# A change to a kernel

A Trainium2 kernel in Tile for eight cores. Each change is traced through the code before it is run; then its result is given, and at the end why.

## The inputs

From the reference program:

~~~python
kernel_name = 'mk_xattn_ffn_d1_seqx_r4_3297f5'
~~~

The reference program's inputs, by name, type and shape, before any split over the cores:

~~~text
x: bfloat16 [32, 256, 256]
ctx_1024: bfloat16 [32, 77, 256]
L0_xattn_Wq: bfloat16 [256, 256]
L0_xattn_bq: bfloat16 [256]
L0_xattn_Wk: bfloat16 [256, 256]
L0_xattn_bk: bfloat16 [256]
L0_xattn_Wv: bfloat16 [256, 256]
L0_xattn_bv: bfloat16 [256]
L0_xattn_Wo: bfloat16 [256, 256]
L0_xattn_bo: bfloat16 [256]
L0_ffn_w1_w: bfloat16 [1024, 256]
L0_ffn_w1_s: bfloat16 [1024]
L0_ffn_w2_w: bfloat16 [1024, 256]
L0_ffn_w2_s: bfloat16 [1024]
L0_ffn_h1_w: bfloat16 [1024, 1024]
L0_ffn_h1_s: bfloat16 [1024]
L0_ffn_h2_w: bfloat16 [1024, 1024]
L0_ffn_h2_s: bfloat16 [1024]
L0_ffn_w3_w: bfloat16 [256, 1024]
L0_ffn_w3_s: bfloat16 [256]
~~~

## The kernel

This version passes the check below.

~~~python
from concourse import mybir
import concourse.bass as bass
AF = mybir.ActivationFunctionType
ALU = mybir.AluOpType
BF = mybir.dt.bfloat16
F32 = mybir.dt.float32
I32 = mybir.dt.int32
AX = mybir.AxisListType
ALL = ("core_a", "core_b", "hbm")
P = 128
NB = 4
CUT = 4
TK = 77
H = 8
NEG = -1.0e30
EPS = 1e-5
SCALE = 32.0 ** -0.5
def input_shard_spec():
    return {
        "x": (ALL, None, None),
        "ctx_1024": (ALL, None, None),
        "L0_ffn_w1_w": (ALL, None),
        "L0_ffn_w1_s": (ALL,),
        "L0_ffn_w2_w": (ALL, None),
        "L0_ffn_w2_s": (ALL,),
        "L0_ffn_h1_w": (ALL, None),
        "L0_ffn_h1_s": (ALL,),
        "L0_ffn_h2_w": (ALL, None),
        "L0_ffn_h2_s": (ALL,),
        "L0_ffn_w3_w": (None, ALL),
    }
def _run(g, n=None):
    while n is None or n > 0:
        if next(g, "end") == "end":
            return
        if n is not None:
            n -= 1
def kernel(tc, ins, outs):
    nc = tc.nc
    out = outs[0]
    x_in = ins["x"]
    ctx_in = ins["ctx_1024"]
    NT = 2 * NB
    with (
        tc.sbuf_pool(name="const", bufs=1) as cp,
        tc.sbuf_pool(name="work", bufs=2) as wp,
        tc.psum_pool(name="psf", bufs=4) as psf,
        tc.psum_pool(name="pss", bufs=2) as pss,
        tc.psum_pool(name="pst", bufs=2) as pst,
    ):
        ENG = mybir.EngineType
        order = tc.manual_schedule(engines={ENG.PE, ENG.Activation, ENG.DVE, ENG.Pool})
        order.__enter__()
        nc.scalar.preload_act_table_set("natural_log_exp_and_others")
        xs = cp.tile([P, NB, 2, 256], BF, name="xs")
        cx = cp.tile([TK, NB, 256], BF, name="cx")
        wn = {n: cp.tile([P, 2, 256], BF, name="n_" + n) for n in ("Wq", "Wk", "Wv", "Wo")}
        bias = cp.tile([P, 2, 2], BF, name="bias")
        bo = cp.tile([P, 256], BF, name="bo")
        bv = cp.tile([TK, 256], BF, name="bv")
        sc = cp.tile([P, 6], BF, name="sc")
        wnat = cp.tile([P, 2560], BF, name="wnat")
        w3nat = cp.tile([P, 2, P], BF, name="w3nat")
        offs = {"w1": (0, 256), "w2": (256, 256), "h1": (512, 1024), "h2": (1536, 1024)}
        wz = cp.tile([P, 512], BF, name="wz")
        nc.vector.memset(wz[:], 0.0)
        def warm(n, w=512):
            ps = psf.tile([P, 512], F32, name="pz", tag="f")
            for _ in range(n):
                nc.tensor.matmul(ps[:, 0:w], wz[:, 0:P], wz[:, 0:w], start=True, stop=True)
        blk = cp.tile([P, 4, TK], BF, name="blk")
        ident = cp.tile([P, P], BF, name="ident")
        nc.vector.memset(ident[:], 1.0)
        nc.vector.memset(blk[:], 1.0)
        nc.gpsimd.affine_select(out=ident[:], in_=ident[:], pattern=[[-1, P]], compare_op=ALU.is_equal,
                                fill=0.0, base=0, channel_multiplier=1)
        def ldw(e, n):
            e.dma_start(out=wn[n][:], in_=ins["L0_xattn_" + n].rearrange("(t p) d -> p t d", p=P))
        def ldf(e, n):
            o, w = offs[n]
            e.dma_start(out=wnat[:, o:o + w], in_=ins[f"L0_ffn_{n}_w"][:])
        def lds(e, n):
            i = list(offs).index(n)
            e.dma_start(out=sc[:, i:i + 1], in_=ins[f"L0_ffn_{n}_s"].rearrange("(p o) -> p o", o=1))
        nc.sync.dma_start(out=xs[:, 0], in_=x_in[0].rearrange("(t p) d -> p t d", p=P))
        ldw(nc.scalar, "Wk")
        nc.sync.dma_start(out=cx[:], in_=ctx_in.rearrange("b k d -> k b d"))
        ldw(nc.scalar, "Wq")
        ldf(nc.sync, "w1")
        ldf(nc.sync, "w2")
        lds(nc.sync, "w1")
        lds(nc.sync, "w2")
        ldf(nc.sync, "h1")
        ldw(nc.sync, "Wv")
        ldw(nc.sync, "Wo")
        ldf(nc.sync, "h2")
        nc.sync.dma_start(out=w3nat[:], in_=ins["L0_ffn_w3_w"].rearrange("(t p) i -> p t i", p=P))
        nc.sync.dma_start(out=sc[:, 4:6], in_=ins["L0_ffn_w3_s"].rearrange("(t p) -> p t", p=P))
        nc.sync.dma_start(out=xs[:, 1:NB], in_=x_in[1:NB].rearrange("b (t p) d -> p b t d", p=P))
        for i, n in enumerate(("bk", "bq")):
            nc.gpsimd.dma_start(out=bias[:, i], in_=ins["L0_xattn_" + n].rearrange("(t p) -> p t", p=P))
        lds(nc.gpsimd, "h1")
        lds(nc.gpsimd, "h2")
        nc.gpsimd.affine_select(out=blk[:], in_=blk[:], pattern=[[-32, 4], [0, TK]], compare_op=ALU.is_ge,
                                fill=0.0, base=0, channel_multiplier=1)
        nc.gpsimd.affine_select(out=blk[:], in_=blk[:], pattern=[[32, 4], [0, TK]], compare_op=ALU.is_ge,
                                fill=0.0, base=31, channel_multiplier=-1)
        nc.gpsimd.dma_start(out=bv[:], in_=ins["L0_xattn_bv"][:].partition_broadcast(TK))
        nc.gpsimd.dma_start(out=bo[:], in_=ins["L0_xattn_bo"][:].partition_broadcast(P))
        w12a = cp.tile([P, 8, 4, P], BF, name="w12a")
        h1a = cp.tile([P, 8, 8, P], BF, name="h1a")
        h2a = cp.tile([P, 8, 8, P], BF, name="h2a")
        w3a = cp.tile([P, 8, 256], BF, name="w3a")
        oall = cp.tile([P, NT, 8, 256], BF, name="oall")
        groups = [list(range(8))]
        NSEND = 5 + CUT
        coll_cm = tc.collective(replica_groups=groups, shared_outs=[w12a[:], h1a[:], h2a[:], w3a[:], oall[:]],
                                sems=4 + NSEND)
        coll = coll_cm.__enter__()
        kflat = cp.tile([P, NB, 8 * TK], BF, name="kblk")
        kblk = kflat[:].rearrange("p b (m j k) -> p b m j k", m=2, j=4)
        mask = cp.tile([P, 4, TK], BF, name="mask")
        nc.vector.memset(mask[:], 0.0)
        vext = cp.tile([TK, NB, H, 33], BF, name="vext")
        nc.vector.memset(vext[:, :, :, 32:33], 1.0)
        epst = cp.tile([P, 1], F32, name="epst")
        nc.vector.memset(epst[:], EPS)
        biasf = cp.tile([P, 2, 2], F32, name="biasf")
        def ln_rstd(srcs, act):
            return ln_fin(ln_stats(srcs), len(srcs), act)
        def ln_raw(src):
            st = wp.tile([P, 6], F32, name="st", bufs=4)
            nc.vector.bn_stats(out=st[:], in_=src)
            return st
        def ln_aggr(raws):
            mv = wp.tile([P, len(raws), 2], F32, name=f"mv{len(raws)}", bufs=4)
            for i, st in enumerate(raws):
                nc.vector.bn_aggr(out=mv[:, i], in_=st[:])
            return mv
        def ln_stats(srcs):
            return ln_aggr([ln_raw(s_) for s_ in srcs])
        def ln_fin(mv, n, act):
            y = wp.tile([P, n], I32, name=f"y{n}", bufs=4)
            yf = y[:].bitcast(F32)
            a = wp.tile([P, n], F32, name=f"a{n}", bufs=4)[:]
            if act:
                nc.scalar.activation(out=a, in_=mv[:, :, 1], func=AF.Ln, bias=epst[:])
                nc.scalar.activation(out=yf, in_=a, func=AF.Exp, scale=-0.5)
            else:
                e = nc.gpsimd
                v = wp.tile([P, n], F32, name=f"v{n}", bufs=4)[:]
                e.tensor_scalar(out=v, in0=mv[:, :, 1], scalar1=EPS, scalar2=None, op0=ALU.add)
                e.tensor_scalar(out=y[:], in0=v.bitcast(I32), scalar1=-0.5, scalar2=1597463007.0,
                                op0=ALU.mult, op1=ALU.add)
                for _ in range(2):
                    e.tensor_tensor(out=a, in0=yf, in1=yf, op=ALU.mult)
                    e.tensor_tensor(out=a, in0=a, in1=v, op=ALU.mult)
                    e.tensor_scalar(out=a, in0=a, scalar1=-0.5, scalar2=1.5, op0=ALU.mult, op1=ALU.add)
                    e.tensor_tensor(out=yf, in0=a, in1=yf, op=ALU.mult)
            return mv, yf
        def ln_apply(dst, src, mvy, i, e=None):
            mv, yf = mvy
            return (e or nc.vector).tensor_scalar(out=dst, in0=src, scalar1=mv[:, i, 0:1], scalar2=yf[:, i:i + 1],
                                    op0=ALU.subtract, op1=ALU.mult)
        def evac(e, dst, src):
            if e is nc.scalar:
                nc.scalar.copy(out=dst, in_=src)
            else:
                return nc.vector.tensor_copy(out=dst, in_=src)
        def transp2(dst, src, eng, early=True):
            ps = pst.tile([P, 2, P], BF, name="pT", tag="t") if early else pss.tile([P, 2, P], BF, name="pTs", tag="S")
            for k in range(2):
                nc.tensor.transpose(ps[:, k], src[:, k * P:(k + 1) * P], ident[:])
            return evac(eng, dst, ps[:])
        wT = {n: cp.tile([P, 2, 256], BF, name="t_" + n) for n in wn}
        wt_ps = {}
        def wtrans(n, ev=True):
            ps = psf.tile([P, 2, 256], BF, name="pWT", tag="f")
            for t in range(2):
                for k in range(2):
                    nc.tensor.transpose(ps[:, k, t * P:(t + 1) * P], wn[n][:, t, k * P:(k + 1) * P], ident[:])
            wt_ps[n] = ps
            if ev:
                wt_evac(n)
        def wt_evac(n):
            nc.scalar.copy(out=wT[n][:], in_=wt_ps[n][:])
        cT = cp.tile([P, 2, NB, TK], BF, name="cT")
        def ctx_T(b0, n):
            pc = psf.tile([P, 2, NB, 80], BF, name="pc", tag="f")
            for i in range(n):
                for k in range(2):
                    nc.tensor.transpose(pc[:, k, i, 0:TK], cx[:, b0 + i, k * P:(k + 1) * P], ident[0:TK, 0:TK])
            return pc
        def ctx_ev(pc, b0, n, eng):
            evac(eng, cT[:, :, b0:b0 + n], pc[:, :, 0:n, 0:TK])
        def kproj_mm(b0, n):
            pk = psf.tile([P, 2, n, TK], F32, name="pk", tag="f")
            for m in range(2):
                for k in range(2):
                    nc.tensor.matmul(pk[:, m], wT["Wk"][:, k, m * P:(m + 1) * P], cT[:, k, b0:b0 + n],
                                     start=k == 0, stop=k == 1)
            return pk
        def kproj_ev(pk, b0, b, m):
            nc.vector.scalar_tensor_tensor(
                out=kblk[:, b, m], in0=pk[:, m, b - b0].unsqueeze(1).to_broadcast([P, 4, TK]),
                scalar=biasf[:, 0, m:m + 1], in1=blk[:], op0=ALU.add, op1=ALU.mult)
        def vproj_mm(b):
            pv = psf.tile([TK, 256], F32, name="pv", tag="f")
            for k in range(2):
                nc.tensor.matmul(pv[:], cT[:, k, b], wT["Wv"][:, k], start=k == 0, stop=k == 1)
            return pv
        def vproj_ev(pv, b):
            nc.vector.tensor_tensor(
                out=vext[:, b, :, 0:32], in0=pv[:].rearrange("p (h d) -> p h d", d=32),
                in1=bv[:].rearrange("p (h d) -> p h d", d=32), op=ALU.add)
        def vproj(b):
            vproj_ev(vproj_mm(b), b)
        xb = cp.tile([P, NT, 256], F32, name="xb")
        x1s, xT1s = {}, {}
        def resid(e, ts):
            for t in ts:
                e.tensor_tensor(out=xb[:, t], in0=xs[:, t // 2, t % 2], in1=bo[:], op=ALU.add)
        def s_xhat(st, t, mvy, i, e=None):
            st["xh"] = wp.tile([P, 256], BF, name="xh", bufs=3)
            ln_apply(st["xh"][:], xs[:, t // 2, t % 2], mvy, i, e)
        def s_xT(st, t, eng=None):
            st["xT"] = wp.tile([P, 2, P], BF, name="xT", bufs=3)
            transp2(st["xT"][:], st["xh"], eng or nc.vector, t < 2)
        def s_q(st, t):
            pq = pst.tile([P, 2, P], F32, name="pq", tag="t") if t < 2 else pss.tile([P, 2, P], F32, name="pqs", tag="S")
            for m in range(2):
                for k in range(2):
                    nc.tensor.matmul(pq[:, m], wT["Wq"][:, k, m * P:(m + 1) * P], st["xT"][:, k],
                                     start=k == 0, stop=k == 1)
            st["qT"] = wp.tile([P, 2, P], BF, name="qT", bufs=3)
            nc.vector.tensor_tensor(out=st["qT"][:], in0=pq[:],
                                    in1=biasf[:, 1].unsqueeze(2).to_broadcast([P, 2, P]), op=ALU.add)
        def s_S(st, t, m):
            b = t // 2
            if m == 0:
                st["Sm"] = wp.tile([P, H, TK], BF, name="Sm", bufs=3)
                st["Pm"] = wp.tile([P, H, TK], BF, name="Pm", bufs=3)
            S = pss.tile([P, 4, TK], F32, name="S", tag="S")
            hs = slice(4 * m, 4 * m + 4)
            pe_mask = t == 0
            if pe_mask:
                nc.tensor.matmul(S[:], ident[:], mask[:], start=True, stop=False)
            nc.tensor.matmul(S[:], st["qT"][:, m], kflat[:, b, 4 * TK * m:4 * TK * (m + 1)], start=not pe_mask, stop=True)
            if t % 2 == 0 and not pe_mask:
                nc.vector.tensor_tensor(out=S[:], in0=S[:], in1=mask[:], op=ALU.add)
            st["S", m] = S
        def s_mx(st, m):
            st["mx", m] = wp.tile([P, 4, 1], F32, name="mx", bufs=4)
            nc.vector.tensor_reduce(out=st["mx", m][:, :, 0], in_=st["S", m][:], axis=AX.X, op=ALU.max)
        def s_sub(st, m):
            nc.vector.tensor_tensor(out=st["Sm"][:, 4 * m:4 * m + 4], in0=st["S", m][:],
                                    in1=st["mx", m][:].to_broadcast([P, 4, TK]), op=ALU.subtract)
        def s_exp(st, h0, h1):
            nc.scalar.activation(out=st["Pm"][:, h0:h1], in_=st["Sm"][:, h0:h1], func=AF.Exp, scale=SCALE)
        def s_PT(st, t, m, eng=None):
            if m == 0:
                st["PT"] = wp.tile([TK, H, P], BF, name="PT", bufs=3)
            hs = slice(4 * m, 4 * m + 4)
            pP = pst.tile([TK, 4, P], BF, name="pP", tag="t")
            for h in range(4):
                nc.tensor.transpose(pP[:, h], st["Pm"][:, 4 * m + h], ident[:])
            evac(eng or nc.vector, st["PT"][:, hs], pP[:])
        def s_PV(st, t):
            s_PV1(st, t)
            s_PV2(st)
        def s_PV1(st, t):
            pO = pst.tile([P, H, 33], F32, name="pO", tag="t")
            for h in range(H):
                nc.tensor.matmul(pO[:, h], st["PT"][:, h], vext[:, t // 2, h], start=True, stop=True)
            st["pO"] = pO
        def s_PV2(st):
            pO = st["pO"]
            rz = wp.tile([P, H, 1], F32, name="rz", bufs=3)
            nc.vector.reciprocal(out=rz[:], in_=pO[:, :, 32:33])
            st["O"] = wp.tile([P, H, 32], BF, name="O", bufs=3)
            nc.vector.tensor_tensor(out=st["O"][:], in0=pO[:, :, 0:32], in1=rz[:].to_broadcast([P, H, 32]), op=ALU.mult)
        def s_OT(st, t):
            st["OT"] = wp.tile([P, 2, P], BF, name="OT", bufs=3)
            transp2(st["OT"][:], st["O"][:].rearrange("p h d -> p (h d)"), nc.scalar)
        def s_Wo(st, t):
            py = pst.tile([P, 256], F32, name="py", tag="t")
            for k in range(2):
                nc.tensor.matmul(py[:], st["OT"][:, k], wT["Wo"][:, k], start=k == 0, stop=k == 1)
            st["py"] = py
        def s_x1(st, t):
            x1s[t] = wp.tile([P, 256], F32, name="x1", bufs=6)
            nc.vector.tensor_tensor(out=x1s[t][:], in0=st["py"][:], in1=xb[:, t], op=ALU.add)
        def s_x1hat(st, t, mvy, i):
            st["xh1"] = wp.tile([P, 256], BF, name="xh1", bufs=3)
            return ln_apply(st["xh1"][:], x1s[t][:], mvy, i)
        def ln_in(ts):
            return ln_fin(ln_stats([xs[:, t // 2, t % 2] for t in ts]), len(ts), False)
        sts = [{} for _ in range(NT)]
        cur = {}
        def f_in(ts, by_tanh=False):
            N = len(ts) * P
            G = 512 // N
            xT1 = xT1s[ts]
            hT = wp.tile([P, 8, N], BF, name="hT", tag="hg", bufs=6)
            cur[ts] = hT
            for mp in range(8 // G):
                p1 = psf.tile([P, G, N], F32, name="p1", tag="f")
                p2 = psf.tile([P, G, N], F32, name="p2", tag="f")
                th = wp.tile([P, G, N], BF, name="th", tag="th", bufs=3)
                cuts = [(0, G)] if mp < 8 // G - 1 else [(0, G // 2), (G // 2, G)]
                for pp, w0 in ((p1, 0), (p2, 2)):
                    for i in range(G):
                        for k in range(2):
                            nc.tensor.matmul(pp[:, i], w12a[:, G * mp + i, w0 + k], xT1[:, k], start=k == 0, stop=k == 1)
                    if w0 == 0:
                        for c0, c1 in cuts:
                            nc.scalar.activation(out=th[:, c0:c1], in_=p1[:, c0:c1], func=AF.Tanh if by_tanh else AF.Silu,
                                                 scale=0.5 if by_tanh else 1.0)
                        yield
                if by_tanh:
                    u = wp.tile([P, G, N], F32, name="u", tag="u", bufs=2)
                    nc.vector.scalar_tensor_tensor(out=u[:], in0=th[:], scalar=1.0, in1=p1[:], op0=ALU.add, op1=ALU.mult)
                    nc.vector.scalar_tensor_tensor(out=hT[:, G * mp:G * mp + G], in0=u[:], scalar=0.5, in1=p2[:],
                                                   op0=ALU.mult, op1=ALU.mult)
                else:
                    for c0, c1 in cuts:
                        nc.vector.tensor_tensor(out=hT[:, G * mp + c0:G * mp + c1], in0=th[:, c0:c1], in1=p2[:, c0:c1],
                                                op=ALU.mult)
                yield
        def f_hid(ts, wa):
            N = len(ts) * P
            G = 512 // N
            src = cur[ts]
            g = wp.tile([P, 8, N], BF, name="g", tag="hg", bufs=6)
            for mp in range(8 // G):
                p1 = psf.tile([P, G, N], F32, name="p1", tag="f")
                for i in range(G):
                    for k in range(8):
                        nc.tensor.matmul(p1[:, i], wa[:, G * mp + i, k], src[:, k], start=k == 0, stop=k == 7)
                        if (i * 8 + k + 1) * N % 1024 == 0 and (i, k) != (G - 1, 7):
                            yield
                cuts = [(0, G)] if mp < 8 // G - 1 or len(ts) > 1 else [(0, G // 2), (G // 2, G)]
                for c0, c1 in cuts:
                    nc.scalar.activation(out=g[:, G * mp + c0:G * mp + c1], in_=p1[:, c0:c1], func=AF.Gelu)
                yield
            cur[ts] = g
        sem_i = [4]
        ov = out.rearrange("(r q) t d -> r q t d", r=8).rearrange("r q (t p) d -> (q t) p r d", p=P)
        def f_out(ts):
            n = len(ts)
            ob = wp.tile([P, n, 256], BF, name=f"ob{n}")
            p3 = psf.tile([P, 2, 256], F32, name="p3", tag="f")
            src = cur[ts]
            for i, t in enumerate(ts):
                for k in range(8):
                    nc.tensor.matmul(p3[:, i], src[:, k, i * P:(i + 1) * P], w3a[:, k], start=k == 0, stop=k == 7)
                if i < n - 1:
                    yield
            for i, t in enumerate(ts):
                nc.vector.tensor_tensor(out=ob[:, i], in0=p3[:, i], in1=x1s[t][:], op=ALU.add)
            yield
            cut = CUT if ts == (NT - 1,) else 1
            for c in range(cut):
                r = slice(c * P // cut, (c + 1) * P // cut)
                recv = coll.sems[sem_i[0]]
                sem_i[0] += 1
                dst = oall[r, ts[0]:ts[0] + n]
                inc = coll.remote_dma_broadcast_einops(dst, ob[r], remote_sem=recv, repeat="R p t f -> S p t R f")
                coll.wait_inc(recv, inc, acquire=[dst])
                for t in ts:
                    nc.sync.dma_start(out=ov[t][r], in_=oall[r, t])
        diag = cp.tile([P, 6, P], BF, name="diag")
        mine = []
        def mk_diag(e, i, n, f=None):
            e.tensor_tensor(out=diag[:, i:i + n], in0=ident[:].unsqueeze(1).to_broadcast([P, n, P]),
                            in1=sc[:, i:i + n].unsqueeze(2).to_broadcast([P, n, P]), op=ALU.mult)
        def shard_T(i, o, nblk, mt, m0, eng):
            ps = psf.tile([P, nblk, P], F32, name="pw", tag="f")
            for k in range(nblk):
                s_ = wnat[:, o + k * P:o + (k + 1) * P] if i < 4 else w3nat[:, k]
                d_ = i + k if i == 4 else (i + k // 2 if i == 0 else i)
                nc.tensor.matmul(ps[:, k], s_, diag[:, d_], start=True, stop=True)
            evac(eng, mt[:, m0:m0 + nblk], ps[:])
        mt12 = cp.tile([P, 4, P], BF, name="mine12")
        mth1 = cp.tile([P, 8, P], BF, name="mineh1")
        mth2 = cp.tile([P, 8, P], BF, name="mineh2")
        mt3 = cp.tile([P, 2, P], BF, name="mine3")
        def send(pi, dst, mt):
            if pi < 3:
                inc = coll.remote_dma_broadcast_einops(dst[:], mt[:], remote_sem=coll.sems[pi], repeat="R p k f -> S p R k f")
            else:
                inc = coll.remote_dma_broadcast_einops(dst[:], mt[:].rearrange("p k f -> p (k f)"),
                                                       remote_sem=coll.sems[pi], repeat="R p f -> S p R f")
            mine.append((pi, inc, dst))
        def xT1_for(ts):
            tl = wp.tile([P, 2, len(ts) * P], BF, name=f"xT1_{len(ts)}", bufs=4)
            xT1s[ts] = tl
            return [tl[:, :, i * P:(i + 1) * P] for i in range(len(ts))]
        (d1,) = xT1_for((1,))
        (d0,) = xT1_for((0,))
        A, B = {}, {}
        mvA = ln_stats([xs[:, 0, 1]])
        mvB = ln_stats([xs[:, 0, 0]])
        warm(11, 256)
        wtrans("Wk", False)
        pc = ctx_T(0, 1)
        yA = ln_fin(mvA, 1, True)
        wt_evac("Wk")
        warm(1, 256)
        wtrans("Wq", False)
        s_xhat(A, 1, yA, 0)
        ctx_ev(pc, 0, 1, nc.vector)
        nc.vector.tensor_copy(out=biasf[:, 0], in_=bias[:, 0])
        nc.scalar.copy(out=wT["Wq"][:, 0], in_=wt_ps["Wq"][:, 0])
        nc.scalar.copy(out=wT["Wq"][:, 1], in_=wt_ps["Wq"][:, 1])
        nc.vector.tensor_copy(out=biasf[:, 1], in_=bias[:, 1])
        s_xT(A, 1)
        mk_diag(nc.gpsimd, 0, 2)
        mk_diag(nc.gpsimd, 2, 1)
        yB = ln_fin(mvB, 1, True)
        pk0 = kproj_mm(0, 1)
        s_xhat(B, 0, yB, 0, nc.gpsimd)
        kproj_ev(pk0, 0, 0, 0)
        s_q(A, 1)
        kproj_ev(pk0, 0, 0, 1)
        warm(3, 256)
        s_S(A, 1, 0)
        s_mx(A, 0)
        shard_T(0, 0, 4, mt12, 0, nc.scalar)
        s_S(A, 1, 1)
        s_mx(A, 1)
        s_sub(A, 0)
        s_sub(A, 1)
        wtrans("Wv")
        send(0, w12a, mt12)
        mk_diag(nc.gpsimd, 3, 1)
        nc.gpsimd.affine_select(out=mask[:], in_=mask[:], pattern=[[0, 4], [-1, TK]], compare_op=ALU.is_ge,
                                fill=NEG, base=0, channel_multiplier=1)
        resid(nc.gpsimd, (1, 0))
        mk_diag(nc.gpsimd, 4, 2)
        warm(2, 256)
        s_xT(B, 0)
        s_exp(A, 0, 4)
        vproj(0)
        s_exp(A, 4, 8)
        s_PT(A, 1, 0)
        s_PT(A, 1, 1)
        s_q(B, 0)
        shard_T(2, 512, 4, mth1, 0, nc.scalar)
        s_PV1(A, 1)
        s_PV2(A)
        shard_T(2, 1024, 4, mth1, 4, nc.scalar)
        wtrans("Wo")
        send(1, h1a, mth1)
        s_S(B, 0, 0)
        s_mx(B, 0)
        s_sub(B, 0)
        s_OT(A, 1)
        s_S(B, 0, 1)
        s_mx(B, 1)
        s_exp(B, 0, 4)
        pc = ctx_T(1, 3)
        shard_T(3, 1536, 4, mth2, 0, nc.scalar)
        s_Wo(A, 1)
        s_x1(A, 1)
        mvA = ln_stats([x1s[1][:]])
        shard_T(3, 2048, 4, mth2, 4, nc.scalar)
        send(2, h2a, mth2)
        s_sub(B, 1)
        warm(2, 512)
        yA = ln_fin(mvA, 1, True)
        s_exp(B, 4, 8)
        s_x1hat(A, 1, yA, 0)
        s_PT(B, 0, 0)
        nc.scalar.preload_act_table_set("silu_and_others")
        ctx_ev(pc, 1, 3, nc.scalar)
        warm(2, 512)
        transp2(d1, A["xh1"], nc.vector)
        raw2 = ln_raw(xs[:, 1, 0])
        s_PT(B, 0, 1)
        raw3 = ln_raw(xs[:, 1, 1])
        y23 = ln_fin(ln_aggr([raw2, raw3]), 2, False)
        def arrived(n):
            for pi, inc, dst in mine[:n]:
                coll.wait_inc(coll.sems[pi], inc, acquire=[dst[:]])
            del mine[:n]
        arrived(2)
        f1 = f_in((1,))
        _run(f1, 1)
        s_PV1(B, 0)
        s_PV2(B)
        pk0 = kproj_mm(1, 1)
        kproj_ev(pk0, 1, 1, 0)
        kproj_ev(pk0, 1, 1, 1)
        _run(f1, 1)
        s_OT(B, 0)
        _run(f1, 1)
        s_Wo(B, 0)
        s_x1(B, 0)
        shard_T(4, 0, 2, mt3, 0, nc.scalar)
        send(3, w3a, mt3)
        _run(f1, 1)
        for i in range(2):
            s_xhat(sts[2 + i], 2 + i, y23, i)
        yB = ln_rstd([x1s[0][:]], False)
        arrived(2)
        pv1 = vproj_mm(1)
        vproj_ev(pv1, 1)
        resid(nc.gpsimd, range(2, NT))
        def on(f, *a):
            return lambda: f(*a)
        kept = {}
        def it_ln1(ts):
            def a():
                kept[ts] = ln_in(ts)
            def b():
                for i, t in enumerate(ts):
                    s_xhat(sts[t], t, kept[ts], i)
            return [a, b]
        def it_q(ts):
            return [on(f, sts[t], t) for f in (s_xT, s_q) for t in ts]
        def it_S(ts):
            def f(t, m):
                s_S(sts[t], t, m)
                s_mx(sts[t], m)
                s_sub(sts[t], m)
            return [on(f, t, m) for m in range(2) for t in ts]
        def it_rest(ts, ds):
            def ex():
                for t in ts:
                    s_exp(sts[t], 0, H)
            def wo(t):
                s_Wo(sts[t], t)
                s_x1(sts[t], t)
            def nrm():
                kept[ts, 1] = ln_rstd([x1s[t][:] for t in ts], False)
            def hat():
                for i, t in enumerate(ts):
                    s_x1hat(sts[t], t, kept[ts, 1], i)
            def tr(i, t):
                transp2(ds[i], sts[t]["xh1"], nc.vector)
            return ([ex] + [on(s_PT, sts[t], t, m) for m in range(2) for t in ts] + [on(s_PV, sts[t], t) for t in ts]
                    + [on(s_OT, sts[t], t) for t in ts] + [on(wo, t) for t in ts] + [nrm, hat]
                    + [on(tr, i, t) for i, t in enumerate(ts)])
        side = {}
        def at(items, *where):
            where = [(w, n) for w, ns in where for n in ns]
            assert len(items) == len(where), (len(items), len(where))
            for w, f in zip(where, items):
                side.setdefault(w, []).append(f)
        def go(*segs):
            for label, g, *n in segs:
                i = 0
                while not n or i < n[0]:
                    if next(g, "end") == "end":
                        break
                    for f in side.pop((label, i), ()):
                        f()
                    i += 1
            assert not side, list(side)
        def hatB():
            s_x1hat(B, 0, yB, 0)
        def trB():
            transp2(d0, B["xh1"], nc.vector)
        d23, d45 = xT1_for((2, 3)), xT1_for((4, 5))
        d67 = xT1_for((6,)) + xT1_for((7,))
        def kp(b):
            pk = kproj_mm(b, 1)
            for m in range(2):
                kproj_ev(pk, b, b, m)
        at([hatB, trB], ("h1_1", (3, 5)))
        at(it_q((2, 3)), ("h1_1", (1, 2, 2, 3)))
        at(it_S((2, 3)), ("h1_1", (4, 6)), ("h2_1a", (0, 2)))
        at([on(vproj, 2), on(vproj, 3), on(kp, 2), on(kp, 3)], ("h1_1", (7,)), ("h2_1b", (1,)), ("h1_0", (2, 4)))
        at(it_ln1((4, 5)), ("h2_1b", (0,)), ("h1_0", (2,)))
        at(it_rest((2, 3), d23), ("f0", (3,)), ("h2_1b", (2, 3)), ("h1_0", (0, 1, 2, 3, 5, 5, 6, 7, 7)),
           ("h2_0", (5, 6, 7)))
        at(it_q((4, 5)), ("h1_0", (4, 6, 7)), ("h2_0", (0,)))
        at(it_S((4, 5)), ("h2_0", (1, 3, 5, 7)))
        rest = (("h1", (5, 6, 7, 8, 10, 11, 13, 14, 15)), ("h2", (0, 1, 8, 10, 11)))
        at(it_rest((4, 5), d45), ("fb23", (5,)), *((w + "_23", n) for w, n in rest))
        at(it_ln1((6, 7)), ("h1_23", (2, 9)))
        at(it_q((6, 7)), ("h2_23", (2, 3, 4, 5)))
        at(it_S((6, 7)), ("h2_23", (6, 9, 12, 14)))
        at(it_rest((6, 7), d67), ("fb45", (5,)), *((w + "_45", n) for w, n in rest))
        def seg():
            fs = {}
            def lazy(name, f, *a):
                def g():
                    if name not in fs:
                        fs[name] = f(*a)
                    yield from iter(lambda: next(fs[name], "end"), "end")
                return g()
            yield "h1_1", lazy("h1_1", f_hid, (1,), h1a)
            yield "h2_1a", lazy("h2_1", f_hid, (1,), h2a), 4
            yield "f0", lazy("f0", f_in, (0,), True)
            yield "h2_1b", lazy("h2_1", f_hid, (1,), h2a)
            yield "h1_0", lazy("h1_0", f_hid, (0,), h1a)
            yield "h2_0", lazy("h2_0", f_hid, (0,), h2a)
            prev = (1,)
            for ts in ((2, 3), (4, 5)):
                n = "%d%d" % ts
                if ts == (2, 3):
                    yield "o1", lazy("o1", f_out, (1,))
                yield "fa" + n, lazy("f" + n, f_in, ts), 2
                if ts == (2, 3):
                    yield "o0", lazy("o0", f_out, (0,))
                else:
                    yield "o23", lazy("o23", f_out, (2, 3))
                yield "fb" + n, lazy("f" + n, f_in, ts)
                yield "h1_" + n, lazy("h1_" + n, f_hid, ts, h1a)
                yield "h2_" + n, lazy("h2_" + n, f_hid, ts, h2a)
            yield "fa6", lazy("f6", f_in, (6,)), 2
            yield "o45", lazy("o45", f_out, (4, 5))
            yield "fb6", lazy("f6", f_in, (6,))
            yield "f7", lazy("f7", f_in, (7,))
            yield "h1_6", lazy("h1_6", f_hid, (6,), h1a)
            yield "h1_7", lazy("h1_7", f_hid, (7,), h1a)
            yield "h2_6", lazy("h2_6", f_hid, (6,), h2a)
            yield "h2_7a", lazy("h2_7", f_hid, (7,), h2a), 2
            yield "o6", lazy("o6", f_out, (6,))
            yield "h2_7b", lazy("h2_7", f_hid, (7,), h2a)
            yield "o7", lazy("o7", f_out, (7,))
        go(*seg())
        order.__exit__(None, None, None)
        coll_cm.__exit__(None, None, None)
~~~

## The check

Each version is built for the chip and then run in the instruction-level simulator with its race detector on. The run must end, and the outputs must be finite and agree with the reference within bounds. A version can fail by a data race, a semaphore race, a deadlock, NaN or inf, wrong values, a read of memory that it has not written, or a refusal by the build. The simulator fills memory that was never written with NaN and refuses most reads of bytes that still belong to an earlier tile. Tile gives a tile its slot at its first write; tiles of one tag take their slots in the order in which the code first writes them, while other ready work may be reordered; a deadlock over slots is found when the kernel is built.

## Change 1, to the kernel above

~~~diff
--- before.py
+++ after.py
@@ -460,21 +460,22 @@
         s_mx(B, 1)
         s_exp(B, 0, 4)
         pc = ctx_T(1, 3)
+        ctx_ev(pc, 1, 3, nc.scalar)
         shard_T(3, 1536, 4, mth2, 0, nc.scalar)
         s_Wo(A, 1)
         s_x1(A, 1)
         mvA = ln_stats([x1s[1][:]])
-        shard_T(3, 2048, 4, mth2, 4, nc.scalar)
-        send(2, h2a, mth2)
         s_sub(B, 1)
         warm(2, 512)
+        pk0 = kproj_mm(1, 1)
         yA = ln_fin(mvA, 1, True)
         s_exp(B, 4, 8)
         s_x1hat(A, 1, yA, 0)
         s_PT(B, 0, 0)
+        shard_T(3, 2048, 4, mth2, 4, nc.scalar)
+        send(2, h2a, mth2)
         nc.scalar.preload_act_table_set("silu_and_others")
-        ctx_ev(pc, 1, 3, nc.scalar)
-        warm(2, 512)
+        warm(1, 512)
         transp2(d1, A["xh1"], nc.vector)
         raw2 = ln_raw(xs[:, 1, 0])
         s_PT(B, 0, 1)
@@ -489,16 +490,14 @@
         _run(f1, 1)
         s_PV1(B, 0)
         s_PV2(B)
-        pk0 = kproj_mm(1, 1)
         kproj_ev(pk0, 1, 1, 0)
         kproj_ev(pk0, 1, 1, 1)
-        _run(f1, 1)
+        shard_T(4, 0, 2, mt3, 0, nc.scalar)
+        send(3, w3a, mt3)
         s_OT(B, 0)
         _run(f1, 1)
         s_Wo(B, 0)
         s_x1(B, 0)
-        shard_T(4, 0, 2, mt3, 0, nc.scalar)
-        send(3, w3a, mt3)
         _run(f1, 1)
         for i in range(2):
             s_xhat(sts[2 + i], 2 + i, y23, i)
@@ -510,12 +509,12 @@
         def on(f, *a):
             return lambda: f(*a)
         kept = {}
-        def it_ln1(ts):
+        def it_ln1(ts, e=None):
             def a():
                 kept[ts] = ln_in(ts)
             def b():
                 for i, t in enumerate(ts):
-                    s_xhat(sts[t], t, kept[ts], i)
+                    s_xhat(sts[t], t, kept[ts], i, e)
             return [a, b]
         def it_q(ts):
             return [on(f, sts[t], t) for f in (s_xT, s_q) for t in ts]
@@ -568,15 +567,15 @@
             pk = kproj_mm(b, 1)
             for m in range(2):
                 kproj_ev(pk, b, b, m)
-        at([hatB, trB], ("h1_1", (3, 5)))
+        at([hatB, trB], ("h1_1", (3, 6)))
         at(it_q((2, 3)), ("h1_1", (1, 2, 2, 3)))
         at(it_S((2, 3)), ("h1_1", (4, 6)), ("h2_1a", (0, 2)))
         at([on(vproj, 2), on(vproj, 3), on(kp, 2), on(kp, 3)], ("h1_1", (7,)), ("h2_1b", (1,)), ("h1_0", (2, 4)))
-        at(it_ln1((4, 5)), ("h2_1b", (0,)), ("h1_0", (2,)))
-        at(it_rest((2, 3), d23), ("f0", (3,)), ("h2_1b", (2, 3)), ("h1_0", (0, 1, 2, 3, 5, 5, 6, 7, 7)),
+        at(it_ln1((4, 5), nc.gpsimd), ("h2_1b", (0,)), ("h1_0", (2,)))
+        at(it_rest((2, 3), d23), ("f0", (3,)), ("h2_1b", (3,)), ("h1_0", (0, 1, 2, 3, 4, 5, 6, 6, 7, 7)),
            ("h2_0", (5, 6, 7)))
-        at(it_q((4, 5)), ("h1_0", (4, 6, 7)), ("h2_0", (0,)))
-        at(it_S((4, 5)), ("h2_0", (1, 3, 5, 7)))
+        at(it_q((4, 5)), ("h1_0", (5, 7)), ("h2_0", (0, 0)))
+        at(it_S((4, 5)), ("h2_0", (2, 3, 6, 7)))
         rest = (("h1", (5, 6, 7, 8, 10, 11, 13, 14, 15)), ("h2", (0, 1, 8, 10, 11)))
         at(it_rest((4, 5), d45), ("fb23", (5,)), *((w + "_23", n) for w, n in rest))
         at(it_ln1((6, 7)), ("h1_23", (2, 9)))
~~~

### Trace

**Step 1. The diff, in order.**
- Hunk 1: `ctx_ev(pc, 1, 3, nc.scalar)` moves up, directly behind `ctx_T(1, 3)`. `shard_T(3, 2048, ...)` and `send(2, ...)` move behind `s_PT(B, 0, 0)`. `kproj_mm(1, 1)` moves up. One `warm` drops from 2 matmuls to 1. PSUM tag "f" (4 slots), `cT`, `mth2` and `coll.sems[2]` are touched.
- Hunk 2: the old `pk0` line goes. One `_run(f1, 1)` between `kproj_ev` and `s_OT(B, 0)` goes. `shard_T(4, ...)` and `send(3, ...)` take its place, ahead of `s_OT`.
- Hunk 3: `it_ln1` takes an engine `e` and passes it to `s_xhat`.
- Hunk 4: `at(...)` positions move for `trB`, `it_rest((2, 3))`, `it_q((4, 5))` and `it_S((4, 5))`; `it_ln1((4, 5))` keeps its positions and has its xhat on Pool now.

**Step 2. Does `kproj_mm(1, 1)` read `cT` before it is written?** It reads `cT[:, k, 1:2]`. `ctx_ev(pc, 1, 3, nc.scalar)` writes `cT[:, :, 1:4]` and is now written before it. `wT["Wk"]` is long since evacuated. The read is ordered behind its writer.

**Step 3. Tag "f" through hunks 1 and 2.** First writes in order, up to `p2` of mp 0:
- n0 `pc`
- n1 `pw` (1536)
- n2 `pz`
- n3 `pk0`
- n4 `pw` (2048)
- n5 `pz`
- n6 `p1` of `f1`
- n7 `pw` (w3)
- n8 `p2` of `f1`

With four slots, n4 needs n0, whose only reader is the `ctx_ev` copy written earlier on ScalarE. n5 needs n1, copied by ScalarE earlier. n6 needs n2, which has no reader. n7 needs n3, and both `kproj_ev(pk0, ...)` lines precede `shard_T(4, ...)`. n8 needs n4, copied before the Silu preload. Each release stands ahead of the first write that needs it, so no slot cycle appears.

**Step 4. Collective bookkeeping.** `mine` holds (0, 1, 2) when the first `arrived(2)` waits on sems 0 and 1 and deletes those two entries. `send(3)` then appends, and the second `arrived(2)` covers 2 and 3. Each send still follows its evacuation: `mth2[:, 0:4]` and `[:, 4:8]` are both written before `send(2)`, and `mt3` before `send(3)`. The `h2a` and `w3a` waits precede `go`. Nothing is lost here.

**Step 5. How many trips does `f1` need, and how many does it get?** `f1 = f_in((1,))`, so N = 128, G = 512 // 128 = 4, and `range(8 // G)` gives mp = 0, 1. In the inner loop the first `yield` stands under `if w0 == 0:`, at the indentation of `for c0, c1 in cuts`. The second stands after the product. That is two yields per mp and four in all:
- resume 1: `p1` matmuls and Silu for mp 0, yield
- resume 2: `p2` matmuls for mp 0, `hT[:, 0:4]` written, yield
- resume 3: `p1` matmuls for mp 1 and Silu in two cuts, yield
- resume 4: `p2` matmuls for mp 1, then `hT[:, 4:6]` and `hT[:, 6:8]` written, yield

The position `("f0", (3,))` is consistent with this count, since `f_in((0,), True)` also has indices 0 to 3 and `assert not side` demands that index 3 exist.

`_run(g, 1)` calls `next` once, decrements n to 0 and leaves. Calls before the change: after `arrived(2)`, after `kproj_ev`, after `s_OT`, after `send(3, ...)`, which is four. Calls after it: after `arrived(2)`, after `s_OT(B, 0)`, after `s_x1(B, 0)`, which is three.

**Step 6. Is the fourth resume made somewhere else?** `seg()` builds its own generators: `h1_1`, `h2_1`, `f0`, `h1_0`, and later `f23`, `f45`, `f6`, `f7`. The `"f" + n` names exist only for (2, 3) and (4, 5). None refers to the variable `f1`, and no added line calls `_run(f1)`. The generator therefore stays suspended after resume 3. `p2` of mp 1 is never written, and `hT[:, 4:8]`, 4 x 128 bf16 columns in each partition, has no writer.

**Step 7. Who reads the missing half?** `cur[ts] = hT` was set on resume 1, so no lookup fails. The first segment is `f_hid((1,), h1a)`: `src = cur[ts]`, and the loop `for k in range(8)` issues `matmul(p1[:, i], wa[:, G * mp + i, k], src[:, k], ...)`. For mp 0, i 0, the matmuls with k = 0..3 read written columns. The one with k = 4 reads `hT[:, 4]`. The tile is the first of tag "hg" (6 slots), so no earlier tile of the tag has written there. These are never-written bytes, read on every schedule. If the simulator let them through, its NaN fill would enter `p1`, then Gelu and token tile 1 of the output.

**Step 8. Remaining places: hunk 3 and the Pool xhat.** `ln_apply` with `e = nc.gpsimd` runs `tensor_scalar` on `xs`, `mv` and `yf`, all SBUF, into the SBUF tile `xh`. No PSUM operand is involved, so the rule in the Trainium skill's GPSIMD page that the engine has no PSUM access is kept.

**Step 9. Hunk 4 counts.** `it_rest((2, 3))` has 1 + 4 + 2 + 2 + 2 + 2 + 2 = 15 items. The positions are 1 + 1 + 10 + 3 = 15. `it_q((4, 5))` has 4 items for 2 + 2 positions, and `it_S((4, 5))` 4 for 4. `f_hid` on one tile yields 8 times, so `h1_1` index 6, `h1_0` index 7 and `h2_0` index 7 exist; `h2_1b` has indices 0..3. The asserts hold.

Within `it_rest`, the order is PT at `h2_1b` 3 and `h1_0` 0, 1, 2; PV at 3, 4; OT at 5, 6; wo at 6, 7; nrm at 7; hat and tr in `h2_0` at 5, 6, 7. Each producer precedes its consumer. `trB` at `h1_1` 6 still precedes `f0`, the reader of `d0`. For tiles 4 and 5, xhat at `h1_0` 2 precedes xT at 5 and 7, q at `h2_0` 0 and S from 2 on.

**Step 10. Weighing.** The reordered PSUM slots, the sends and the moved positions close. The lost fourth resume of `f1` does not: half of `hT` for tile 1 has no writer, and the first hidden layer reads it at k = 4 whatever the timing. The failure expected first is a read of memory never written. NaN in the output would be the same fault seen later.

Verdict before the run: it reads memory that it has not written, or goes out of bounds (chance of passing: 2 in 100).

### Result

The version read memory that it had not written, or went out of bounds.

~~~text
concourse.bass_interp.WorkerFailure: Worker process crashed during simulation: 1 (exit code 1), 2 (exit code 1), 3 (exit code 1), 4 (exit code 1), 5 (exit code 1), 6 (exit code 1), 8 (exit code 1)
Worker 1 raised RuntimeError: Attempt to read data for sbuf tensor hT_466 (id: 83) accessed memory that's uninitialized
(The other workers' errors are in this exception's `raised`, and on stderr.)
~~~

## Trying a fix

Steps 5 to 7 found it. Worker 1's tensor hT_466 (id 83) fits `hT` of `f1`: three resumes for four yields leave `hT[:, 4:8]` unwritten. The dropped `_run(f1, 1)` must return; its old place behind `kproj_ev(pk0, 1, 1, 1)` keeps the moved `shard_T` and `send`.

~~~diff
--- before.py
+++ after.py
@@ -493,4 +493,5 @@
         kproj_ev(pk0, 1, 1, 0)
         kproj_ev(pk0, 1, 1, 1)
+        _run(f1, 1)
         shard_T(4, 0, 2, mt3, 0, nc.scalar)
         send(3, w3a, mt3)
~~~

Four resumes write all eight blocks of `hT` before `h1_1` reads them. In tag "f" `p2` of mp 0 now comes before the w3 `pw`: it needs the slot of `pk0`, whose two readers stand earlier, and `pw` needs that of the 2048 `pw`, already copied. No slot cycle follows. A fault in the moved `at` positions could have been hidden, but their counts and producer orders hold, so passing is likely. Chance of passing: 92 in 100.

The patched version passed the check.

The pass confirms that the missing fourth resume caused the refused read; the patched version was not run on a chip. It cures the fault, and the w3 `shard_T` and `send` now stand behind the second resume and not ahead of it; `_run(f1, 2)` at the last call would also have completed `f1`. The forecast's "needs the slot of `pk0`" and its "needs that of the 2048 `pw`" are false: any free slot of tag "f" serves.

## Why change 1 failed

The deciding rule comes from the code: `f1` is a suspended generator, and it emits nothing past the yield at which it stands. Before the change four `_run(f1, 1)` calls matched its four yields and protected the second half of `hT`. A chip would be harmed too (not run): the writes are absent from the program, so half of the contraction for tile 1 uses stale SBUF bytes.

The trace in hindsight. The forecast before the run was right. Steps 5 and 6 decided it, and step 7 followed the gap to the tile that the message names; these three hold. Step 3 reaches a true conclusion, no slot cycle, but its rule that each first write needs the slot of the tile four places earlier is too strict: a tile may take any free slot of the tag. Step 4 says that `arrived(2)` waits on its sems, which is false: `coll.wait_inc` only declares the count here, and this core's later reads and writes of the buffer in `acquire=` wait for it; the step's bookkeeping holds. The uninitialized read settles step 7's alternative: the simulator refused the bytes before any NaN could reach the output. The patched version keeps the moved evacuations, sends, Pool `xhat` and `at` positions of steps 2 to 4, 8 and 9, and passes, so the checker accepts them together.

To carry over. When a change moves code around a generator that is advanced by hand, count its yields against the resumes that the remaining `_run` calls make (one resume more is needed where instructions stand behind the last yield, as in `f_out`), since a missing resume drops instructions without any Python error. Then check whether a later stage reads the tile that the last resume would have filled.
